# A change to a kernel

A Trainium2 kernel in raw Bass. Each change is traced through the code before it is run; then its result is given, and at the end why.

## The inputs

From the reference program:

~~~python
kernel_name = 'mk_adaln_attn_ffn_d1_seqx_r8_6647e6'
~~~

The reference program's inputs, by name, type and shape:

~~~text
x: float32 [4, 256, 128]
fside_Bx1x1024x16_0: float32 [4, 1, 128, 16]
cond_1024: float32 [4, 128]
L0_cond_W: float32 [128, 128]
L0_cond_fc_bias: float32 [128]
L0_attn_Wq: float32 [128, 1024]
L0_attn_Wkv: float32 [128, 2048]
L0_attn_Wo: float32 [1024, 128]
L0_attn_bo: float32 [128]
L0_attn_rel_emb: float32 [129, 64]
L0_cond2_W_z: float32 [128, 128]
L0_cond2_U_z: float32 [128, 128]
L0_cond2_C_z: float32 [128, 128]
L0_cond2_b_z: float32 [128]
L0_cond2_W_r: float32 [128, 128]
L0_cond2_U_r: float32 [128, 128]
L0_cond2_C_r: float32 [128, 128]
L0_cond2_b_r: float32 [128]
L0_cond2_W: float32 [128, 128]
L0_cond2_U: float32 [128, 128]
L0_cond2_C: float32 [128, 128]
L0_cond2_b: float32 [128]
L0_ffn_gate_w: float32 [8, 128]
L0_ffn_w_gate: float32 [8, 64, 128]
L0_ffn_w_up: float32 [8, 64, 128]
L0_ffn_w_down: float32 [8, 128, 64]
~~~

## The kernel

This version passes the check below.

~~~python
from contextlib import ExitStack
import concourse.bass as bass
from concourse import mybir
F32 = mybir.dt.float32
F16 = mybir.dt.float16
BF16 = mybir.dt.bfloat16
U32 = mybir.dt.uint32
ALU = mybir.AluOpType
ACT = mybir.ActivationFunctionType
AX_X = mybir.AxisListType.X
B, T, D = 4, 256, 128
RANK = 16
HEADS, DH = 16, 64
PAIRS = HEADS // 2
INNER = HEADS * DH
POS = 64
CH = 64
NCH = T // CH
GROUPS = NCH * B
RW = 2 * T - 1
EW = T + CH - 1
SCALE = DH ** -0.5
EXPERTS, HID = 8, 64
LOWEST = 3.0e38
SPLIT = 4096.0
UNROLL = 8
TOK = 128
STEPS_TILE = TOK // B
def build(nc, x, side, cond, w_cond, fc_bias, wq, wkv, wo, bo, rel,
          w_z, u_z, c_z, b_z, w_r, u_r, c_r, b_r, w_c, u_c, c_c, b_c,
          gate_w, w_gate, w_up, w_down, out):
    with ExitStack() as ctx:
        def sb(name, shape, dt=F32):
            return ctx.enter_context(nc.sbuf_tensor(name, shape, dt))
        def sem(name):
            return ctx.enter_context(nc.semaphore(name))
        bank = [ctx.enter_context(nc.psum_tensor(f"bank{i}", [128, 512], F32)) for i in range(8)]
        skew = nc.dram_tensor("skew", (PAIRS, 128, EW), F32, kind="Internal").ap()
        ident = sb("ident", [128, 128])
        flip = sb("flip", [128, 128])
        ones4 = sb("ones4", [128, 4])
        x_nat = sb("x_nat", [128, B * T // 128, D])
        f_nat = sb("f_nat", [128, B, RANK])
        cond_nat = sb("cond_nat", [B, D])
        w_nat = sb("w_nat", [128, D])
        rel_nat = sb("rel_nat", [128, 2, DH])
        rel_end = sb("rel_end", [128, 2])
        cols = sb("cols", [128, 5])
        wq_sb = sb("wq_sb", [128, INNER])
        wkv_sb = sb("wkv_sb", [128, 2 * INNER])
        wo_sb = sb("wo_sb", [128, PAIRS, D])
        wx = sb("wx", [128, 3, D])
        wu = sb("wu", [128, 3, D])
        wc = sb("wc", [128, 3, D])
        gate_nat = sb("gate_nat", [EXPERTS, D])
        ffn_nat = sb("ffn_nat", [128, 3, 512])
        xT = sb("xT", [128, B * T])
        wT = sb("wT", [128, D])
        condT = sb("condT", [128, B])
        ybias = sb("ybias", [128, B])
        fT = sb("fT", [RANK, B, 128])
        mix = sb("mix", [128, B, D])
        yT = sb("yT", [128, B * T])
        kT = sb("kT", [128, B, PAIRS, T])
        qT = sb("qT", [128, NCH, B, PAIRS, CH])
        v_sb = sb("v_sb", [128, B, PAIRS, 2, 128])
        rext = sb("rext", [128, RW + 1])
        vbias = sb("vbias", [128, 3, B])
        ffnT = sb("ffnT", [128, 3, 512])
        gateT = sb("gateT", [128, EXPERTS])
        qa = sb("qa", [128, 2, 128])
        qb = sb("qb", [128, 2, 128])
        e_sb = sb("e_sb", [128, 4, EW])
        pos = sb("pos", [128, PAIRS, T])
        s_sb = sb("s_sb", [128, 2, T])
        p_sb = sb("p_sb", [128, 2, T])
        pt_sb = sb("pt_sb", [128, 2, T])
        nmax = sb("nmax", [128, PAIRS])
        rsum = sb("rsum", [128, PAIRS])
        rinv = sb("rinv", [128, PAIRS])
        o_sb = sb("o_sb", [128, PAIRS, DH])
        oT = sb("oT", [128, PAIRS, CH])
        x1T = sb("x1T", [128, T, B])
        up32 = sb("up32", [128, D])
        parts = sb("parts", [128, 3, 3, D], BF16)
        uw = sb("uw", [128, 3, 2, 2, 3, D], BF16)
        st = {n: sb(n, [128, 2, B], dt) for n, dt in (
            ("tr", F32), ("tz", F32), ("hh", F32), ("d", F32), ("d8", F32), ("q1", F16), ("q8", F32), ("q2", F16),
            ("b1", F16), ("b8", F32), ("b2", F16), ("z8", F32), ("g1", F16), ("g8", F32), ("g2", F16))}
        hist = x_nat[:, :, :].rearrange("p a d -> p (a d)").rearrange("p (t b) -> p t b", b=B)
        hs = sb("hs", [128, B, STEPS_TILE])
        xs = sb("xs", [128, B, STEPS_TILE])
        lg = sb("lg", [128, EXPERTS])
        top = sb("top", [128, 8])
        idx = sb("idx", [128, 8], U32)
        idxf = sb("idxf", [128, 1])
        rw = sb("rw", [128, 1])
        rw2 = sb("rw2", [128, 1])
        pad = sb("pad", [128, 4])
        iota = sb("iota", [128, EXPERTS])
        mask = sb("mask", [128, EXPERTS])
        gm = sb("gm", [128, EXPERTS, HID])
        um = sb("um", [128, EXPERTS, HID])
        th = sb("th", [128, EXPERTS, HID])
        sg, act_h = th, um
        aT = sb("aT", [128, 4, 128])
        y_out = sb("y_out", [128, D])
        ld = {n: sem(f"ld_{n}") for n in ("x", "cond", "rel", "w", "att", "gru", "ffn")}
        consts = sem("consts")
        setup_pe = sem("setup_pe")
        setup_act = sem("setup_act")
        setup_dve = sem("setup_dve")
        dve_self = sem("dve_self")
        kqv_pe, kqv_act, kqv_dve = sem("kqv_pe"), sem("kqv_act"), sem("kqv_dve")
        qa_ready, qb_ready = sem("qa_ready"), sem("qb_ready")
        qr_done, e_ready = sem("qr_done"), sem("e_ready")
        e_stored = [sem(f"e_stored{u}") for u in range(PAIRS)]
        pos_in = [sem(f"pos_in{u}") for u in range(PAIRS)]
        qk_done, s_ready, p_ready = sem("qk_done"), sem("s_ready"), sem("p_ready")
        t_done, pt_ready, pv_done, o_ready = sem("t_done"), sem("pt_ready"), sem("pv_done"), sem("o_ready")
        rinv_ready = sem("rinv_ready")
        ot_done, oT_ready, wo_done, x1_ready = sem("ot_done"), sem("oT_ready"), sem("wo_done"), sem("x1_ready")
        u_self = sem("u_self")
        gru_init = sem("gru_init")
        xp_done = sem("xp_done")
        r_pre, z_pre, c_pre = sem("r_pre"), sem("z_pre"), sem("c_pre")
        tr_ok, tz_ok, hh_ok = sem("tr_ok"), sem("tz_ok"), sem("hh_ok")
        q1_ok, q8_ok, q2_ok = sem("q1_ok"), sem("q8_ok"), sem("q2_ok")
        b1_ok, b8_ok, b2_ok, z8_ok = sem("b1_ok"), sem("b8_ok"), sem("b2_ok"), sem("z8_ok")
        g1_ok, g8_ok, g2_ok, d8_ok, d_ok = sem("g1_ok"), sem("g8_ok"), sem("g2_ok"), sem("d8_ok"), sem("d_ok")
        hist_ok = sem("hist_ok")
        hs_ok, lg_done, gu_done, th_ok = sem("hs_ok"), sem("lg_done"), sem("gu_done"), sem("th_ok")
        rwt_ok, fdve, at_done, aT_ok, y_done, y_ok = (sem("rwt_ok"), sem("fdve"), sem("at_done"), sem("aT_ok"),
                                                      sem("y_done"), sem("y_ok"))
        act_free = sem("act_free")
        stored = sem("stored")
        block = ctx.enter_context(nc.Block())
        col = lambda v: v.rearrange("(p a) -> p a", a=1)
        def kqv_out(item, src, copy):
            kind, a, s = item
            if kind == "k":
                return copy(kT[:, 2 * s:2 * s + 2, a, :], src[:, :].rearrange("p (b n) -> p b n", b=2))
            if kind == "q":
                return copy(qT[:, :, 2 * s:2 * s + 2, a, :], src[:, :].rearrange("p (b c n) -> p c b n", b=2, c=NCH))
            return copy(v_sb[:, a // 2, 4 * s:4 * s + 4, a % 2, :], src[:, :].rearrange("p (h d) -> p h d", h=4))
        @block.sync
        def _(sp):
            sp.dma_start(x_nat[:, :, :], x.rearrange("b (a p) d -> p (b a) d", p=128)).then_inc(ld["x"], 16)
            sp.dma_start(f_nat[:, :, :], side.rearrange("b a p r -> p (b a) r")).then_inc(ld["cond"], 16)
            sp.dma_start(cond_nat[:, :], cond).then_inc(ld["cond"], 16)
            sp.dma_start(w_nat[:, :], w_cond).then_inc(ld["cond"], 16)
            for k, vec in enumerate((fc_bias, bo, b_r, b_z, b_c)):
                sp.dma_start(cols[:, k:k + 1], col(vec)).then_inc(ld["cond"], 16)
            for e in range(2):
                sp.dma_start(rel_nat[:, e, :], rel[0:128, :]).then_inc(ld["rel"], 16)
                sp.dma_start(rel_end[e * DH:(e + 1) * DH, 0:1], rel[2 * POS:2 * POS + 1, :].rearrange("a d -> d a")).then_inc(ld["rel"], 16)
                sp.dma_start(rel_end[e * DH:(e + 1) * DH, 1:2], rel[0:1, :].rearrange("a d -> d a")).then_inc(ld["rel"], 16)
            def skew_unit(g, u):
                sp.wait_ge(e_ready, g * PAIRS + u + 1)
                sp.dma_start(skew[u], e_sb[:, u % 4, :]).then_inc(e_stored[u], 16)
            def unskew_unit(g, u):
                sp.wait_ge(e_stored[u], g * 16 + 16)
                for e in range(2):
                    src = skew[u, e * CH:(e + 1) * CH, :].copy()
                    src = bass.AP(tensor=src.tensor, offset=src.offset + CH - 1, ap=[[EW - 1, CH], [1, T]])
                    sp.dma_start(pos[e * CH:(e + 1) * CH, u, :], src).then_inc(pos_in[u], 16)
            def skew_group(g):
                for u in range(PAIRS + 1):
                    if u < PAIRS:
                        skew_unit(g, u)
                    if u:
                        unskew_unit(g, u - 1)
            skew_group(0)
            with sp.Fori(0, GROUPS - 1) as i:
                skew_group(i + 1)
            with sp.Fori(0, B * T // TOK) as i:
                row = sp.snap(i * STEPS_TILE)
                sp.wait_ge(y_ok, i + 1)
                for b in range(B):
                    sp.dma_start(out[b, bass.ds(row, STEPS_TILE), :],
                                 y_out[b * STEPS_TILE:(b + 1) * STEPS_TILE, :]).then_inc(stored, 16)
            sp.wait_ge(stored, 16 * B * B * T // TOK)
        @block.gpsimd
        def _(pool):
            pool.memset(ident[:, :], 0.0).then_inc(consts, 1)
            pool.memset(flip[:, :], 0.0).then_inc(consts, 1)
            pool.memset(qa[:, :, :], 0.0).then_inc(consts, 1)
            pool.memset(qb[:, :, :], 0.0).then_inc(consts, 1)
            for e in range(EXPERTS):
                pool.memset(iota[:, e:e + 1], float(e))
            pool.memset(rext[:, :], 0.0).then_inc(consts, 1)
            pool.wait_ge(consts, 5)
            pool.affine_select(out=ident[:, :], in_=ident[:, :], compare_op=ALU.not_equal, fill=1.0,
                               base=0, pattern=[[-1, 128]], channel_multiplier=1).then_inc(consts, 1)
            pool.affine_select(out=flip[:, :], in_=flip[:, :], compare_op=ALU.not_equal, fill=1.0,
                               base=-127, pattern=[[1, 128]], channel_multiplier=1).then_inc(consts, 1)
            def stage(dst, ready, used, g, u, first):
                n = g * PAIRS + u
                if not (first and u < 2):
                    pool.wait_ge(used, n - 1)
                for e in range(2):
                    h = slice(e * DH, (e + 1) * DH)
                    ins = pool.tensor_copy(dst[h, u % 2, e * CH:(e + 1) * CH], qT2[h, bass.ds(n * CH, CH)])
                ins.then_inc(ready, 1)
            qT2 = qT[:, :, :, :, :].rearrange("p c b h n -> p (c b h n)")
            pool.wait_ge(kqv_act, KQV_ACT)
            pool.wait_ge(kqv_dve, KQV_DVE)
            for u in range(PAIRS):
                stage(qa, qa_ready, qr_done, 0, u, True)
            def both(i, u):
                stage(qa, qa_ready, qr_done, i + 1, u, False)
            for u in range(PAIRS):
                both(0, u)
                stage(qb, qb_ready, qk_done, 0, u, True)
            with pool.Fori(1, GROUPS - 1) as i:
                for u in range(PAIRS):
                    both(i, u)
                    stage(qb, qb_ready, qk_done, i, u, False)
            for u in range(PAIRS):
                stage(qb, qb_ready, qk_done, GROUPS - 1, u, False)
            with pool.Fori(0, T // UNROLL) as i:
                for k in range(UNROLL):
                    pool.wait_ge(d_ok, i * UNROLL + k + 2)
                    pool.tensor_copy(hist[:, bass.ds(i * UNROLL + k, 1), :], st["d"][:, k % 2:k % 2 + 1, :]).then_inc(hist_ok, 1)
        @block.tensor
        def _(pe):
            mm = pe.matmul
            pe.wait_ge(consts, 7)
            pe.wait_ge(ld["x"], 16)
            for s in range(2):
                for k in range(4):
                    ins = pe.transpose(bank[s][:, k * 128:(k + 1) * 128], x_nat[:, s * 4 + k, :], ident[:, :])
                ins.then_inc(setup_pe, 1)
            pe.wait_ge(ld["cond"], 128)
            pe.transpose(bank[2][:, 0:128], w_nat[:, :], ident[:, :])
            pe.transpose(bank[2][:, 128:128 + B], cond_nat[:, :], ident[0:B, 0:B]).then_inc(setup_pe, 1)
            for b in range(B):
                ins = pe.transpose(bank[3][0:RANK, b * 128:(b + 1) * 128], f_nat[:, b, :], ident[:, :])
            ins.then_inc(setup_pe, 1)
            pe.wait_ge(ld["rel"], 96)
            pe.transpose(bank[4][:, 0:128], rel_nat[:, :, :].rearrange("p a d -> p (a d)"), flip[:, :]).then_inc(setup_pe, 1)
            pe.wait_ge(setup_act, 2)
            for b in range(B):
                ins = mm(bank[5][:, b * 128:(b + 1) * 128], fT[:, b, :], fT[:, b, :], start=True, stop=True)
            ins.then_inc(setup_pe, 1)
            pe.wait_ge(setup_dve, 5)
            pe.wait_ge(setup_act, 3)
            for b in range(B):
                mm(bank[7 - b][:, 0:T], mix[:, b, :], xT[:, b * T:(b + 1) * T],
                   start=True, stop=True).then_inc(setup_pe, 1)
            pe.wait_ge(ld["ffn"], 64)
            for j in range(3):
                for k in range(4):
                    ins = pe.transpose(bank[j][:, k * 128:(k + 1) * 128], ffn_nat[:, j, k * 128:(k + 1) * 128], ident[:, :])
                ins.then_inc(setup_pe, 1)
            pe.wait_ge(ld["gru"], 144)
            pe.transpose(bank[3][:, 0:EXPERTS], gate_nat[:, :], ident[0:EXPERTS, 0:EXPERTS])
            for k in range(3):
                ins = mm(bank[3][:, 16 + 4 * k:20 + 4 * k], wc[:, k, :], condT[:, :], start=True, stop=True)
            ins.then_inc(setup_pe, 1)
            pe.wait_ge(ld["att"], 48)
            pe.wait_ge(setup_act, 7)
            pe.wait_ge(setup_dve, SETUP_DVE)
            pe.wait_ge(setup_act, SETUP_ACT)
            for n, (kind, a, s) in enumerate(KQV):
                if n >= 8:
                    pe.wait_ge(*((kqv_act, n // 2 - 3) if n % 2 == 0 else (kqv_dve, (n - 1) // 2 - 3)))
                half = slice(s * 512, (s + 1) * 512)
                if kind == "k":
                    ins = mm(bank[n % 8][:, :], wkv_sb[:, a * 128:(a + 1) * 128], yT[:, half], start=True, stop=True)
                elif kind == "q":
                    ins = mm(bank[n % 8][:, :], wq_sb[:, a * 128:(a + 1) * 128], yT[:, half], start=True, stop=True)
                else:
                    ins = mm(bank[n % 8][:, :], yT[:, a * 128:(a + 1) * 128], wkv_sb[:, INNER + s * 512:INNER + (s + 1) * 512],
                             start=True, stop=True)
                ins.then_inc(kqv_pe, 1)
            kT2 = kT[:, :, :, :].rearrange("p b h n -> p (b h n)")
            v2 = v_sb[:, :, :, :, :].rearrange("p b h r d -> p (b h r d)")
            def positions(g, u, first):
                n = g * PAIRS + u
                pe.wait_ge(qa_ready, n + 1)
                if not (first and u < 2):
                    pe.wait_ge(e_ready, n - 1)
                mm(bank[u % 2][:, 0:EW], qa[:, u % 2, :], rext[:, bass.ds(T - CH - (g // B) * CH, EW)],
                   start=True, stop=True).then_inc(qr_done, 1)
            def scores(g, u, first):
                n = g * PAIRS + u
                pe.wait_ge(qb_ready, n + 1)
                if not (first and u < 2):
                    pe.wait_ge(s_ready, n - 1)
                mm(bank[2 + u % 2][:, 0:T], qb[:, u % 2, :], kT2[:, bass.ds(((g % B) * PAIRS + u) * T, T)],
                   start=True, stop=True).then_inc(qk_done, 1)
            def transpose_p(g, u, first):
                n = g * PAIRS + u
                pe.wait_ge(p_ready, n + 1)
                if not (first and u < 2):
                    pe.wait_ge(o_ready, n - 1)
                for r in range(2):
                    ins = pe.transpose(bank[4 + u % 2][:, r * 128:(r + 1) * 128], p_sb[:, u % 2, r * 128:(r + 1) * 128], ident[:, :])
                ins.then_inc(t_done, 1)
            def values(g, u):
                n = g * PAIRS + u
                pe.wait_ge(pt_ready, n + 1)
                for r in range(2):
                    ins = mm(bank[4 + u % 2][:, T:T + 128], pt_sb[:, u % 2, r * 128:(r + 1) * 128],
                             v2[:, bass.ds((((g % B) * PAIRS + u) * 2 + r) * 128, 128)], start=(r == 0), stop=(r == 1))
                ins.then_inc(pv_done, 1)
            def project(g):
                pe.wait_ge(o_ready, g * PAIRS + PAIRS)
                for u in range(0, PAIRS, 2):
                    ins = pe.transpose(bank[6][:, u * 64:u * 64 + 128], o_sb[:, u:u + 2, :].rearrange("p u d -> p (u d)"), ident[:, :])
                ins.then_inc(ot_done, 1)
                pe.wait_ge(oT_ready, g * 4 + 4)
                for u in range(PAIRS):
                    ins = mm(bank[7][:, 0:CH], wo_sb[:, u, :], oT[:, u, :], start=(u == 0), stop=(u == PAIRS - 1))
                ins.then_inc(wo_done, 1)
            def group(g, ahead, first):
                for u in range(PAIRS + 2):
                    if u < PAIRS:
                        if ahead:
                            positions(g + 1, u, False)
                        scores(g, u, first)
                    if 1 <= u <= PAIRS:
                        transpose_p(g, u - 1, first)
                    if u >= 2:
                        values(g, u - 2)
                if not first:
                    pe.wait_ge(x1_ready, g)
                project(g)
            pe.wait_ge(kqv_act, KQV_ACT)
            pe.wait_ge(kqv_dve, KQV_DVE)
            for u in range(PAIRS):
                positions(0, u, True)
            group(0, True, True)
            with pe.Fori(1, GROUPS - 1) as i:
                group(i, True, False)
            group(GROUPS - 1, False, False)
            x1f = x1T[:, :, :].rearrange("p t b -> p (t b)")
            pe.wait_ge(x1_ready, GROUPS)
            pe.wait_ge(gru_init, 6)
            with pe.Fori(0, 2) as c:
                pe.wait_ge(hh_ok, c * 128)
                for k in range(3):
                    mm(bank[k][:, :], wx[:, k, :], x1f[:, bass.ds(c * 512, 512)], start=True, stop=True)
                    mm(bank[k][:, :], ident[:, :], vbias[:, k:k + 1, :].broadcast_to([128, 128, B]), start=False, stop=True,
                       skip_group_check=True)
                with pe.Fori(0, 128 // UNROLL) as i:
                    for k in range(UNROLL):
                        t = c * 128 + i * UNROLL + k
                        w = bass.ds((i * UNROLL + k) * B, B)
                        now, before = k % 2, 1 - k % 2
                        def product(gate, use, low, operand):
                            for j in range(3):
                                last = mm(bank[gate][:, w], uw[:, gate, use, low, j, :], operand, start=False, stop=True,
                                          skip_group_check=True)
                            return last
                        if True:
                            pe.wait_ge(b1_ok, t + 1)
                            product(0, 1, 0, st["b1"][:, before, :])
                            product(1, 1, 0, st["b1"][:, before, :])
                            pe.wait_ge(b2_ok, t + 1)
                            product(0, 1, 1, st["b2"][:, before, :])
                            product(1, 1, 1, st["b2"][:, before, :])
                        pe.wait_ge(g1_ok, t + 1)
                        product(0, 0, 0, st["g1"][:, before, :])
                        product(1, 0, 0, st["g1"][:, before, :])
                        pe.wait_ge(g2_ok, t + 1)
                        product(0, 0, 1, st["g2"][:, before, :]).then_inc(r_pre, 1)
                        product(1, 0, 1, st["g2"][:, before, :]).then_inc(z_pre, 1)
                        pe.wait_ge(q1_ok, t + 1)
                        product(2, 0, 0, st["q1"][:, now, :])
                        pe.wait_ge(q2_ok, t + 1)
                        product(2, 0, 1, st["q2"][:, now, :]).then_inc(c_pre, 1)
            pe.wait_ge(hh_ok, T)
            with pe.Fori(0, B * T // TOK) as i:
                hflat = hs[:, :, :].rearrange("p b t -> p (b t)")
                pe.wait_ge(hs_ok, i + 1)
                pe.wait_ge(fdve, i * FD)
                mm(bank[3][:, 0:EXPERTS], hflat, gateT[:, :], start=True, stop=True).then_inc(lg_done, 1)
                mm(bank[4][:, :], hflat, ffnT[:, 0, :], start=True, stop=True).then_inc(gu_done, 1)
                mm(bank[5][:, :], hflat, ffnT[:, 1, :], start=True, stop=True).then_inc(gu_done, 1)
                mm(bank[6][:, 0:D], xs[:, :, :].rearrange("p b t -> p (b t)"), ident[:, :], start=True, stop=False)
                pe.wait_ge(fdve, i * FD + FD - 1)
                for k in range(4):
                    ins = pe.transpose(bank[7][:, k * 128:(k + 1) * 128],
                                       act_h[:, 2 * k:2 * k + 2, :].rearrange("p e n -> p (e n)"), ident[:, :])
                ins.then_inc(at_done, 1)
                pe.wait_ge(aT_ok, i + 1)
                for k in range(4):
                    ins = mm(bank[6][:, 0:D], aT[:, k, :], ffnT[:, 2, k * 128:(k + 1) * 128], start=False, stop=(k == 3))
                ins.then_inc(y_done, 1)
        @block.scalar
        def _(act):
            act.dma_start(wkv_sb[:, :], wkv).then_inc(ld["att"], 16)
            act.dma_start(wq_sb[:, :], wq).then_inc(ld["att"], 16)
            act.dma_start(wo_sb[:, :, :], wo.rearrange("(u p) d -> p u d", p=128)).then_inc(ld["att"], 16)
            for k, (w_, u_, c_) in enumerate(((w_r, u_r, c_r), (w_z, u_z, c_z), (w_c, u_c, c_c))):
                act.dma_start(wx[:, k, :], w_).then_inc(ld["gru"], 16)
                act.dma_start(wu[:, k, :], u_).then_inc(ld["gru"], 16)
                act.dma_start(wc[:, k, :], c_).then_inc(ld["gru"], 16)
            act.dma_start(gate_nat[:, :], gate_w).then_inc(ld["ffn"], 16)
            for j, w_ in enumerate((w_gate, w_up)):
                act.dma_start(ffn_nat[:, j, :].rearrange("p (a d) -> p a d", a=4),
                              w_.rearrange("e n d -> (e n) d").rearrange("(a p) d -> p a d", p=128)).then_inc(ld["ffn"], 16)
            act.dma_start(ffn_nat[:, 2, :].rearrange("p (e n) -> p e n", e=EXPERTS),
                          w_down.rearrange("e d n -> d e n")).then_inc(ld["ffn"], 16)
            cp = lambda o, i: act.activation(o, i, ACT.Copy)
            act.wait_ge(setup_pe, 3)
            cp(wT[:, :], bank[2][:, 0:128]).then_inc(setup_act, 1)
            act.wait_ge(setup_pe, 4)
            cp(fT[:, :, :].rearrange("p b n -> p (b n)"), bank[3][0:RANK, :]).then_inc(setup_act, 1)
            act.wait_ge(setup_pe, 5)
            cp(rext[:, T - POS:T + POS], bank[4][:, 0:128]).then_inc(setup_act, 1)
            act.wait_ge(setup_dve, 3)
            for b in range(B):
                act.wait_ge(setup_pe, 7 + b)
                act.activation(yT[:, b * T:(b + 1) * T], bank[7 - b][:, 0:T], ACT.Gelu,
                               bias=ybias[:, b:b + 1]).then_inc(setup_act, 1)
            for j in range(3):
                act.wait_ge(setup_pe, 11 + j)
                cp(ffnT[:, j, :], bank[j][:, :]).then_inc(setup_act, 1)
            for n, item in enumerate(KQV):
                if n % 2 == 0:
                    act.wait_ge(kqv_pe, n + 1)
                    kqv_out(item, bank[n % 8], cp).then_inc(kqv_act, 1)
            def move_e(g, u, first):
                n = g * PAIRS + u
                act.wait_ge(qr_done, n + 1)
                if not (first and u < 4):
                    act.wait_ge(e_stored[(u - 4) % PAIRS], 16 * g + (16 if u >= 4 else 0))
                cp(e_sb[:, u % 4, :], bank[u % 2][:, 0:EW]).then_inc(e_ready, 1)
            def exps(g, u, first):
                n = g * PAIRS + u
                act.wait_ge(s_ready, n + 1)
                if not (first and u < 2):
                    act.wait_ge(t_done, n - 1)
                act.activation(p_sb[:, u % 2, :], s_sb[:, u % 2, :], ACT.Exp, bias=nmax[:, u:u + 1], scale=-1.0,
                               accum_out=rsum[:, u:u + 1]).then_inc(p_ready, 1)
            def project(g):
                act.wait_ge(ot_done, g + 1)
                for odd in range(2):
                    for e in range(2):
                        cp(oT[e * DH:(e + 1) * DH, odd::2, :],
                           bank[6][odd * DH:(odd + 1) * DH, :].rearrange("p (u n) -> p u n", u=4)[:, :, e * CH:(e + 1) * CH]).then_inc(oT_ready, 1)
            def group(g, ahead, first):
                for u in range(PAIRS):
                    exps(g, u, first)
                    if ahead:
                        move_e(g + 1, u, False)
                project(g)
            for u in range(PAIRS):
                move_e(0, u, True)
            group(0, True, True)
            with act.Fori(1, GROUPS - 1) as i:
                group(i, True, False)
            group(GROUPS - 1, False, False)
            with act.Fori(0, 2) as c:
                with act.Fori(0, 128 // UNROLL) as i:
                    for k in range(UNROLL):
                        t = c * 128 + i * UNROLL + k
                        w = bass.ds((i * UNROLL + k) * B, B)
                        now = k % 2
                        act.wait_ge(r_pre, t + 1)
                        act.activation(st["tr"][:, now, :], bank[0][:, w], ACT.Tanh, scale=0.5).then_inc(tr_ok, 1)
                        act.wait_ge(z_pre, t + 1)
                        act.activation(st["tz"][:, now, :], bank[1][:, w], ACT.Tanh, scale=0.5).then_inc(tz_ok, 1)
                        act.wait_ge(c_pre, t + 1)
                        act.activation(st["hh"][:, now, :], bank[2][:, w], ACT.Tanh).then_inc(hh_ok, 1)
            with act.Fori(0, B * T // TOK) as i:
                act.wait_ge(hist_ok, i * STEPS_TILE + STEPS_TILE)
                act.wait_ge(y_done, i)
                act.activation(hs[:, :, :], hist[:, bass.ds(i * STEPS_TILE, STEPS_TILE), :].rearrange("p t b -> p b t"),
                               ACT.Copy, scale=0.5)
                cp(xs[:, :, :], x1T[:, bass.ds(i * STEPS_TILE, STEPS_TILE), :].rearrange("p t b -> p b t")).then_inc(hs_ok, 1)
                act.wait_ge(fdve, i * FD + 2)
                act.activation(rw[:, :], top[:, 0:1], ACT.Tanh, scale=0.5).then_inc(rwt_ok, 1)
                act.wait_ge(fdve, i * FD + 7)
                act.activation(th[:, :, :], gm[:, :, :], ACT.Tanh, scale=0.5).then_inc(th_ok, 1)
                act.wait_ge(at_done, i + 1)
                cp(aT[:, :, :].rearrange("p a n -> p (a n)"), bank[7][:, :]).then_inc(aT_ok, 1)
        @block.vector
        def _(dve):
            cp = dve.tensor_copy
            count = [0]
            def link(ins):
                count[0] += 1
                ins.then_inc(dve_self, 1)
                dve.wait_ge(dve_self, count[0])
            dve.wait_ge(setup_pe, 1)
            cp(xT[:, 0:512], bank[0][:, :]).then_inc(setup_dve, 1)
            dve.wait_ge(setup_pe, 3)
            cp(xT[:, 512:1024], bank[1][:, :])
            dve.wait_ge(setup_act, 1)
            cp(condT[:, :], bank[2][:, 128:128 + B]).then_inc(setup_dve, 1)
            dve.wait_ge(setup_dve, 2)
            dve.tensor_scalar(ybias[:, :], condT[:, :], cols[:, 0:1], None, ALU.add).then_inc(setup_dve, 1)
            dve.wait_ge(setup_pe, 6)
            dve.wait_ge(setup_act, 1)
            for b in range(B):
                ins = dve.scalar_tensor_tensor(mix[:, b, :], bank[5][:, b * 128:(b + 1) * 128], 1.0 / (D * RANK), wT[:, :],
                                               ALU.mult, ALU.add)
            ins.then_inc(setup_dve, 2)
            dve.wait_ge(consts, 5)
            dve.tensor_scalar(rext[:, 0:T - POS], rext[:, 0:T - POS], rel_end[:, 0:1], None, ALU.add).then_inc(setup_dve, 1)
            dve.tensor_scalar(rext[:, T + POS:RW], rext[:, T + POS:RW], rel_end[:, 1:2], None, ALU.add).then_inc(setup_dve, 1)
            dve.wait_ge(setup_pe, 14)
            cp(gateT[:, :], bank[3][:, 0:EXPERTS]).then_inc(setup_dve, 1)
            for k in range(3):
                dve.tensor_scalar(vbias[:, k, :], bank[3][:, 16 + 4 * k:20 + 4 * k], cols[:, 2 + k:3 + k], None,
                                  ALU.add).then_inc(setup_dve, 1)
            for n, item in enumerate(KQV):
                if n % 2 == 1:
                    dve.wait_ge(kqv_pe, n + 1)
                    kqv_out(item, bank[n % 8], cp).then_inc(kqv_dve, 1)
            for k in range(3):
                link(cp(parts[:, k, 0, :], wu[:, k, :]))
                link(dve.tensor_tensor(up32[:, :], wu[:, k, :], parts[:, k, 0, :], ALU.subtract))
                link(cp(parts[:, k, 1, :], up32[:, :]))
                link(dve.tensor_tensor(parts[:, k, 2, :], up32[:, :], parts[:, k, 1, :], ALU.subtract))
                for use, s in enumerate((0.5, -0.25) if k < 2 else (0.25,)):
                    for low in range(2):
                        ins = dve.tensor_scalar(uw[:, k, use, low, :, :], parts[:, k, :, :], s / SPLIT ** low, None, ALU.mult)
            ins.then_inc(gru_init, 1)
            def scores(g, u, first):
                n = g * PAIRS + u
                dve.wait_ge(qk_done, n + 1)
                dve.wait_ge(pos_in[u], 32 * g + 32)
                if not (first and u < 2):
                    dve.wait_ge(p_ready, n - 1)
                dve.memset(pad[:, u % 2:u % 2 + 1], 0.0)
                dve.tensor_tensor_reduce(out=s_sb[:, u % 2, :], in0=bank[2 + u % 2][:, 0:T], in1=pos[:, u, :], scale=-SCALE,
                                         scalar=LOWEST, op0=ALU.add, op1=ALU.min, accum_out=nmax[:, u:u + 1]).then_inc(s_ready, 1)
            def move_pt(g, u, first):
                n = g * PAIRS + u
                dve.wait_ge(t_done, n + 1)
                if not (first and u < 2):
                    dve.wait_ge(pv_done, n - 1)
                cp(pt_sb[:, u % 2, :], bank[4 + u % 2][:, 0:T]).then_inc(pt_ready, 1)
                dve.reciprocal(rinv[:, u:u + 1], rsum[:, u:u + 1]).then_inc(rinv_ready, 1)
            def normalize(g, u, first):
                n = g * PAIRS + u
                dve.wait_ge(pv_done, n + 1)
                dve.wait_ge(rinv_ready, n + 1)
                if u == 0 and not first:
                    dve.wait_ge(ot_done, g)
                for e in range(2):
                    h = slice(e * CH, (e + 1) * CH)
                    ins = dve.tensor_scalar(o_sb[h, u, :], bank[4 + u % 2][h, T + e * DH:T + (e + 1) * DH], rinv[h, u:u + 1],
                                            None, ALU.mult)
                ins.then_inc(o_ready, 1)
            def group(g, first):
                for u in range(PAIRS + 2):
                    if u < PAIRS:
                        scores(g, u, first)
                    if 1 <= u <= PAIRS:
                        move_pt(g, u - 1, first)
                    if u >= 2:
                        normalize(g, u - 2, first)
                dve.wait_ge(wo_done, g + 1)
                dve.scalar_tensor_tensor(x1f[:, bass.DynSlice((g // B) * CH * B + g % B, CH, B)], bank[7][:, 0:CH], cols[:, 1:2],
                                         xT[:, bass.ds((g % B) * T + (g // B) * CH, CH)], ALU.add, ALU.add).then_inc(x1_ready, 1)
            x1f = x1T[:, :, :].rearrange("p t b -> p (t b)")
            group(0, True)
            with dve.Fori(1, GROUPS) as i:
                group(i, False)
            for n in ("d", "d8"):
                dve.memset(st[n][:, 1, :], 0.0).then_inc(gru_init, 1)
            for n, s in (("b1", b1_ok), ("b2", b2_ok), ("g1", g1_ok), ("g2", g2_ok)):
                dve.memset(st[n][:, 1, :], 0.0).then_inc(s, 1)
            dve.memset(st["b8"][:, 1, :], 0.0).then_inc(gru_init, 3)
            dve.wait_ge(gru_init, 6)
            dve.memset(st["z8"][:, 1, :], 0.0).then_inc(d_ok, 1)
            def split(part, full, low_out, now, full_ok, low_ok):
                pass
            with dve.Fori(0, T // UNROLL) as i:
                for k in range(UNROLL):
                    t = i * UNROLL + k
                    now, before = k % 2, 1 - k % 2
                    s = {n: a[:, now, :] for n, a in st.items()}
                    prev = {n: a[:, before, :] for n, a in st.items()}
                    stt = dve.scalar_tensor_tensor
                    dve.wait_ge(d_ok, t + 1)
                    dve.wait_ge(tr_ok, t + 1)
                    dve.wait_ge(c_pre, t)
                    stt(s["q1"], s["tr"], 1.0, prev["d"], ALU.add, ALU.mult).then_inc(q1_ok, 1)
                    stt(s["q8"], s["tr"], 1.0, prev["d8"], ALU.add, ALU.mult).then_inc(q8_ok, 1)
                    dve.wait_ge(q8_ok, t + 1)
                    stt(s["q2"], s["q1"], -SPLIT, s["q8"], ALU.mult, ALU.add).then_inc(q2_ok, 1)
                    dve.wait_ge(tz_ok, t + 1)
                    stt(s["b1"], s["tz"], -1.0, prev["d"], ALU.add, ALU.mult).then_inc(b1_ok, 1)
                    stt(s["b8"], s["tz"], -1.0, prev["d8"], ALU.add, ALU.mult).then_inc(b8_ok, 1)
                    dve.tensor_scalar(s["z8"], s["tz"], 1.0, SPLIT, ALU.add, ALU.mult).then_inc(z8_ok, 1)
                    dve.wait_ge(b8_ok, t + 1)
                    stt(s["b2"], s["b1"], -SPLIT, s["b8"], ALU.mult, ALU.add).then_inc(b2_ok, 1)
                    dve.wait_ge(hh_ok, t + 1)
                    dve.wait_ge(z8_ok, t + 1)
                    stt(s["g1"], s["tz"], 1.0, s["hh"], ALU.add, ALU.mult).then_inc(g1_ok, 1)
                    dve.tensor_tensor(s["g8"], s["z8"], s["hh"], ALU.mult).then_inc(g8_ok, 1)
                    dve.wait_ge(g8_ok, t + 1)
                    stt(s["g2"], s["g1"], -SPLIT, s["g8"], ALU.mult, ALU.add).then_inc(g2_ok, 1)
                    stt(s["d8"], s["b8"], -0.5, s["g8"], ALU.mult, ALU.add).then_inc(d8_ok, 1)
                    dve.wait_ge(d8_ok, t + 1)
                    dve.wait_ge(hist_ok, t)
                    dve.tensor_scalar(s["d"], s["d8"], 1.0 / SPLIT, None, ALU.mult).then_inc(d_ok, 1)
            with dve.Fori(0, B * T // TOK) as i:
                n = [0]
                def step(ins, wait=True):
                    n[0] += 1
                    ins.then_inc(fdve, 1)
                    if wait:
                        dve.wait_ge(fdve, i * FD + n[0])
                dve.wait_ge(lg_done, i + 1)
                step(cp(lg[:, :], bank[3][:, 0:EXPERTS]))
                dve.memset(pad[:, 2:3], 0.0)
                step(dve.max(top[:, :], lg[:, :]))
                dve.memset(pad[:, 3:4], 0.0)
                step(dve.max_index(idx[:, :], top[:, :], lg[:, :]))
                step(cp(idxf[:, :], idx[:, 0:1]))
                dve.wait_ge(rwt_ok, i + 1)
                step(dve.tensor_scalar(rw2[:, :], rw[:, :], 0.5, 0.5, ALU.mult, ALU.add))
                step(dve.tensor_scalar(mask[:, :], iota[:, :], idxf[:, :], rw2[:, :], ALU.is_equal, ALU.mult))
                dve.wait_ge(gu_done, 2 * i + 2)
                m3 = mask[:, :].unsqueeze(2).broadcast_to([128, EXPERTS, HID])
                pre = lambda k: bank[k][:, :].rearrange("p (e n) -> p e n", e=EXPERTS)
                step(dve.tensor_tensor(gm[:, :, :], pre(4), m3, ALU.mult))
                step(dve.tensor_tensor(um[:, :, :], pre(5), m3, ALU.mult))
                dve.wait_ge(th_ok, i + 1)
                step(dve.scalar_tensor_tensor(sg[:, :, :], th[:, :, :], 1.0, gm[:, :, :], ALU.add, ALU.mult))
                step(dve.scalar_tensor_tensor(act_h[:, :, :], sg[:, :, :], 0.5, um[:, :, :], ALU.mult, ALU.mult))
                assert n[0] == FD - 1
                dve.wait_ge(y_done, i + 1)
                dve.wait_ge(stored, i * 16 * B)
                ins = cp(y_out[:, :], bank[6][:, 0:D])
                step(ins)
                dve.wait_ge(fdve, i * FD + FD)
                dve.memset(idxf[:, :], 0.0).then_inc(y_ok, 1)
KQV = [("q", a, s) for a in range(PAIRS) for s in range(2)] + [("k", a, s) for a in range(PAIRS) for s in range(2)] \
    + [("v", a, s) for a in range(B * T // 128) for s in range(2)]
KQV_ACT = (len(KQV) + 1) // 2
KQV_DVE = len(KQV) // 2
SETUP_ACT = 10
SETUP_DVE = 11
FD = 11
_INS = ['x', 'fside_Bx1x1024x16_0', 'cond_1024', 'L0_cond_W', 'L0_cond_fc_bias', 'L0_attn_Wq', 'L0_attn_Wkv', 'L0_attn_Wo',
        'L0_attn_bo', 'L0_attn_rel_emb', 'L0_cond2_W_z', 'L0_cond2_U_z', 'L0_cond2_C_z', 'L0_cond2_b_z', 'L0_cond2_W_r',
        'L0_cond2_U_r', 'L0_cond2_C_r', 'L0_cond2_b_r', 'L0_cond2_W', 'L0_cond2_U', 'L0_cond2_C', 'L0_cond2_b',
        'L0_ffn_gate_w', 'L0_ffn_w_gate', 'L0_ffn_w_up', 'L0_ffn_w_down']
def kernel(**inputs):
    import numpy as _np
    import concourse.bacc as _bacc
    from concourse import mybir as _mybir
    from concourse.bass_utils import run_bass_kernel_spmd as _run
    nc = _bacc.Bacc("TRN2", target_bir_lowering=False, num_devices=1)
    arrays, args = {}, []
    for name in _INS:
        a = _np.ascontiguousarray(inputs[name])
        arrays[f"in_{name}"] = a
        args.append(nc.dram_tensor(f"in_{name}", a.shape, _mybir.dt.from_np(a.dtype), kind="ExternalInput").ap())
    out = nc.dram_tensor("out", (B, T, D), _mybir.dt.float32, kind="ExternalOutput").ap()
    build(nc, *args, out)
    r = _run(nc, [arrays], core_ids=[0])
    return r.results[0]["out"]
~~~

## The check

Each version is built for the chip and then run in the instruction-level simulator with its race detector on. The run must end, and the outputs must be finite and agree with the reference within bounds. A version can fail by a data race, a semaphore race, a deadlock, NaN or inf, wrong values, a read of memory that it has not written, or a refusal by the build. The simulator fills memory that was never written with NaN and refuses most reads of bytes that still belong to an earlier tile.

## Change 1, to the kernel above

~~~diff
--- before.py
+++ after.py
@@ -97,6 +97,7 @@
         rw = sb("rw", [128, 1])
         rw2 = sb("rw2", [128, 1])
         pad = sb("pad", [128, 4])
+        hist_pad = sb("hist_pad", [128, 1])
         iota = sb("iota", [128, EXPERTS])
         mask = sb("mask", [128, EXPERTS])
         gm = sb("gm", [128, EXPERTS, HID])
@@ -189,6 +190,7 @@
             for e in range(EXPERTS):
                 pool.memset(iota[:, e:e + 1], float(e))
             pool.memset(rext[:, :], 0.0).then_inc(consts, 1)
+            pool.memset(hist_pad[:, :], 0.0).then_inc(hist_ok, 2)
             pool.wait_ge(consts, 5)
             pool.affine_select(out=ident[:, :], in_=ident[:, :], compare_op=ALU.not_equal, fill=1.0,
                                base=0, pattern=[[-1, 128]], channel_multiplier=1).then_inc(consts, 1)
@@ -339,7 +341,7 @@
             pe.wait_ge(x1_ready, GROUPS)
             pe.wait_ge(gru_init, 6)
             with pe.Fori(0, 2) as c:
-                pe.wait_ge(hh_ok, c * 128)
+                pe.wait_ge(g1_ok, c * 128 + 1)
                 for k in range(3):
                     mm(bank[k][:, :], wx[:, k, :], x1f[:, bass.ds(c * 512, 512)], start=True, stop=True)
                     mm(bank[k][:, :], ident[:, :], vbias[:, k:k + 1, :].broadcast_to([128, 128, B]), start=False, stop=True,
@@ -354,13 +356,12 @@
                                 last = mm(bank[gate][:, w], uw[:, gate, use, low, j, :], operand, start=False, stop=True,
                                           skip_group_check=True)
                             return last
-                        if True:
-                            pe.wait_ge(b1_ok, t + 1)
-                            product(0, 1, 0, st["b1"][:, before, :])
-                            product(1, 1, 0, st["b1"][:, before, :])
-                            pe.wait_ge(b2_ok, t + 1)
-                            product(0, 1, 1, st["b2"][:, before, :])
-                            product(1, 1, 1, st["b2"][:, before, :])
+                        pe.wait_ge(b1_ok, t + 1)
+                        product(0, 1, 0, st["b1"][:, before, :])
+                        product(1, 1, 0, st["b1"][:, before, :])
+                        pe.wait_ge(b2_ok, t + 1)
+                        product(0, 1, 1, st["b2"][:, before, :])
+                        product(1, 1, 1, st["b2"][:, before, :])
                         pe.wait_ge(g1_ok, t + 1)
                         product(0, 0, 0, st["g1"][:, before, :])
                         product(1, 0, 0, st["g1"][:, before, :])
@@ -372,10 +373,11 @@
                         pe.wait_ge(q2_ok, t + 1)
                         product(2, 0, 1, st["q2"][:, now, :]).then_inc(c_pre, 1)
             pe.wait_ge(hh_ok, T)
-            with pe.Fori(0, B * T // TOK) as i:
+            def tile(i, first):
                 hflat = hs[:, :, :].rearrange("p b t -> p (b t)")
                 pe.wait_ge(hs_ok, i + 1)
-                pe.wait_ge(fdve, i * FD)
+                if not first:
+                    pe.wait_ge(fdve, i * FD)
                 mm(bank[3][:, 0:EXPERTS], hflat, gateT[:, :], start=True, stop=True).then_inc(lg_done, 1)
                 mm(bank[4][:, :], hflat, ffnT[:, 0, :], start=True, stop=True).then_inc(gu_done, 1)
                 mm(bank[5][:, :], hflat, ffnT[:, 1, :], start=True, stop=True).then_inc(gu_done, 1)
@@ -389,6 +391,9 @@
                 for k in range(4):
                     ins = mm(bank[6][:, 0:D], aT[:, k, :], ffnT[:, 2, k * 128:(k + 1) * 128], start=False, stop=(k == 3))
                 ins.then_inc(y_done, 1)
+            tile(0, True)
+            with pe.Fori(1, B * T // TOK) as i:
+                tile(i, False)
         @block.scalar
         def _(act):
             act.dma_start(wkv_sb[:, :], wkv).then_inc(ld["att"], 16)
@@ -466,9 +471,10 @@
                         act.activation(st["tz"][:, now, :], bank[1][:, w], ACT.Tanh, scale=0.5).then_inc(tz_ok, 1)
                         act.wait_ge(c_pre, t + 1)
                         act.activation(st["hh"][:, now, :], bank[2][:, w], ACT.Tanh).then_inc(hh_ok, 1)
-            with act.Fori(0, B * T // TOK) as i:
-                act.wait_ge(hist_ok, i * STEPS_TILE + STEPS_TILE)
-                act.wait_ge(y_done, i)
+            def tile(i, first):
+                act.wait_ge(hist_ok, i * STEPS_TILE + STEPS_TILE + 2)
+                if not first:
+                    act.wait_ge(y_done, i)
                 act.activation(hs[:, :, :], hist[:, bass.ds(i * STEPS_TILE, STEPS_TILE), :].rearrange("p t b -> p b t"),
                                ACT.Copy, scale=0.5)
                 cp(xs[:, :, :], x1T[:, bass.ds(i * STEPS_TILE, STEPS_TILE), :].rearrange("p t b -> p b t")).then_inc(hs_ok, 1)
@@ -478,6 +484,9 @@
                 act.activation(th[:, :, :], gm[:, :, :], ACT.Tanh, scale=0.5).then_inc(th_ok, 1)
                 act.wait_ge(at_done, i + 1)
                 cp(aT[:, :, :].rearrange("p a n -> p (a n)"), bank[7][:, :]).then_inc(aT_ok, 1)
+            tile(0, True)
+            with act.Fori(1, B * T // TOK) as i:
+                tile(i, False)
         @block.vector
         def _(dve):
             cp = dve.tensor_copy
@@ -570,8 +579,6 @@
             dve.memset(st["b8"][:, 1, :], 0.0).then_inc(gru_init, 3)
             dve.wait_ge(gru_init, 6)
             dve.memset(st["z8"][:, 1, :], 0.0).then_inc(d_ok, 1)
-            def split(part, full, low_out, now, full_ok, low_ok):
-                pass
             with dve.Fori(0, T // UNROLL) as i:
                 for k in range(UNROLL):
                     t = i * UNROLL + k
@@ -581,7 +588,6 @@
                     stt = dve.scalar_tensor_tensor
                     dve.wait_ge(d_ok, t + 1)
                     dve.wait_ge(tr_ok, t + 1)
-                    dve.wait_ge(c_pre, t)
                     stt(s["q1"], s["tr"], 1.0, prev["d"], ALU.add, ALU.mult).then_inc(q1_ok, 1)
                     stt(s["q8"], s["tr"], 1.0, prev["d8"], ALU.add, ALU.mult).then_inc(q8_ok, 1)
                     dve.wait_ge(q8_ok, t + 1)
@@ -600,9 +606,9 @@
                     stt(s["g2"], s["g1"], -SPLIT, s["g8"], ALU.mult, ALU.add).then_inc(g2_ok, 1)
                     stt(s["d8"], s["b8"], -0.5, s["g8"], ALU.mult, ALU.add).then_inc(d8_ok, 1)
                     dve.wait_ge(d8_ok, t + 1)
-                    dve.wait_ge(hist_ok, t)
+                    dve.wait_ge(hist_ok, t + 1)
                     dve.tensor_scalar(s["d"], s["d8"], 1.0 / SPLIT, None, ALU.mult).then_inc(d_ok, 1)
-            with dve.Fori(0, B * T // TOK) as i:
+            def tile(i, first):
                 n = [0]
                 def step(ins, wait=True):
                     n[0] += 1
@@ -629,11 +635,15 @@
                 step(dve.scalar_tensor_tensor(act_h[:, :, :], sg[:, :, :], 0.5, um[:, :, :], ALU.mult, ALU.mult))
                 assert n[0] == FD - 1
                 dve.wait_ge(y_done, i + 1)
-                dve.wait_ge(stored, i * 16 * B)
+                if not first:
+                    dve.wait_ge(stored, i * 16 * B)
                 ins = cp(y_out[:, :], bank[6][:, 0:D])
                 step(ins)
                 dve.wait_ge(fdve, i * FD + FD)
                 dve.memset(idxf[:, :], 0.0).then_inc(y_ok, 1)
+            tile(0, True)
+            with dve.Fori(1, B * T // TOK) as i:
+                tile(i, False)
 KQV = [("q", a, s) for a in range(PAIRS) for s in range(2)] + [("k", a, s) for a in range(PAIRS) for s in range(2)] \
     + [("v", a, s) for a in range(B * T // 128) for s in range(2)]
 KQV_ACT = (len(KQV) + 1) // 2
~~~

### Trace

1. Hunks in order.
   - New SBUF `hist_pad` [128,1] F32.
   - GpSimd: `memset(hist_pad).then_inc(hist_ok, 2)` between the `rext` memset and the consts wait.
   - TensorE: the outer GRU wait becomes `g1_ok, c * 128 + 1` instead of `hh_ok, c * 128`; it guards banks 0 to 2.
   - TensorE: `if True:` is unwrapped.
   - TensorE, ScalarE, VectorE: the FFN loop body becomes `tile(i, first)`, with trip 0 peeled and `Fori(1, 8)`. Peeled waits: `fdve`, `y_done`, `stored`.
   - ScalarE: the `hist_ok` threshold gains 2.
   - VectorE: the empty `split` goes; `wait_ge(c_pre, t)` goes; `hist_ok, t` becomes `hist_ok, t + 1`.

2. `hist_pad`. Nobody reads it; one GpSimd memset writes it in SBUF, legal for that engine. It costs 4 bytes per partition. The large buffers (98304 for kT, qT and v_sb together, 16384 for the attention weights, 12288 for the FFN pair, 9216 for `uw`, and the rest) come to about 206,000 bytes, against about 208 KiB usable by the Trainium skill's SBUF page. There is room.

3. `hist_ok` counts. The memset gives 2, and the copy of step t brings it to t+3. Can the copy of step 0 increment before the memset? Both are on GpSimd; the copy waits `d_ok >= 2`, which needs VectorE to finish step 0. VectorE's step 0 itself waits `hist_ok >= 1` before writing `d`, and only the memset can supply that. So the memset's increment precedes every copy, by a semaphore chain and not merely by queue order. No wait can be met by a different mix of increments: value v >= 3 always means v-2 copies.

4. VectorE `dve.wait_ge(hist_ok, t + 1)`. It guards the write of `st["d"]` slot t%2, last read on GpSimd by the copy of step t-2, `hist[...] <- st["d"][:, k % 2:k % 2 + 1, :]`.
   - t=0: need 1, have 2.
   - t=1: need 2, have 2; slot 1 was zeroed by VectorE, and GpSimd has not read it.
   - t=2: need 3, meaning the copy of step 0 is done; slot 0 is free.
   - t=128: need 129, meaning 127 copies, steps 0 to 126; slot 0 was read by step 126.
   - t=255: need 256, meaning 254 copies, steps 0 to 253; slot 1 was read by step 253.
   The old wait was one step stronger; the new one is exact. Does GpSimd then lose data? The copy of t waits `d_ok >= t + 2`, and slot t%2 is next overwritten at t+2, which requires count t+3, that copy. Closed. `d_ok` starts with 1 from the z8 memset, so t+2 names step t.

5. Could VectorE deadlock? GpSimd reaches its history loop after staging; those copies wait only `d_ok`, which the prior step supplies. At t=1 no copy is needed, and at t=2 the copy of step 0 needs `d_ok` 2, already given. No cycle.

6. ScalarE `hist_ok >= i*32 + 34`. Tile 0: 34 = 2 + 32 copies, steps 0 to 31, exactly the rows read. Tile 4: 162 = 2 + 160. Tile 7: 258 = 2 + 256, the final total. Reached without excess and never early.

7. Removed `wait_ge(c_pre, t)`. It ordered the writes of `q1` and `q2` slot t%2 after TensorE's reads at step t-2, `product(2, 0, 0, st["q1"][:, now, :])`, and so on. What remains? At step t-1 VectorE ran `wait_ge(hh_ok, t)`. ScalarE increments `hh_ok` for step t-1 only after `wait_ge(c_pre, t)`. TensorE increments `c_pre` on the last q2 product of step t-1, and matmuls complete in program order per the Trainium skill's TensorE page. So at step t even the step t-1 reads are finished. For t=2, `hh_ok >= 2` was waited for in step 1, implying `c_pre >= 2`, steps 0 and 1 done. For t=0 and t=1 the slots have no reader yet. The removed wait was implied. `q8` is read only by VectorE itself.

8. TensorE `wait_ge(g1_ok, c*128 + 1)`. For c=0 it needs 1: the initial memset of g1 gives 1, before VectorE's `gru_init` wait. For c=1 it needs 129 = 1 + 128 steps, so g1 of step 127. That instruction follows `wait_ge(hh_ok, 128)` on VectorE, so ScalarE's reads of bank 2, and of banks 0 and 1 before it on its strictly FIFO queue, have ended. The rewritten banks are free of readers. Does VectorE reach step 127's g1 without TensorE's c=1 work? It needs `r_pre`, `z_pre`, `c_pre` of step 127, all issued in c=0. No deadlock.
   For c=0 the old wait was on 0 and ordered nothing; `x1_ready >= GROUPS` still stands above it.

9. The unwrapped `if True:` leaves the same instructions in the same order. `split` was never called.

10. Peeled tiles. Trip 0 drops `fdve >= 0`, `y_done >= 0` and `stored >= 0`, all empty waits. Each engine executes 1 + 7 = 8 tiles; the sync queue still loops 8 times with `y_ok, i + 1`. With i=0 the waits are `hs_ok 1`, `fdve 10`, `aT_ok 1` on TensorE; `hist_ok 34`, `fdve 2`, `fdve 7`, `at_done 1` on ScalarE; `lg_done 1`, `rwt_ok 1`, `gu_done 2`, `th_ok 1`, `y_done 1`, `fdve 11` on VectorE, besides the `fdve` wait in each `step`. `n = [0]` is remade per call, so the assert of 10 holds in both traces. `bass.ds(0, 32)` takes an integer as the `group(0, ...)` calls do.
   Trip 1: TensorE waits `fdve 11`, ScalarE `y_done 1`, VectorE `stored 64` = one tile's four stores. Trip 7: 77, 7, 448. The `first` guard drops nothing from trips 1 to 7.

11. Weighing. The riskiest access is VectorE's rewrite of `st["d"]` one copy earlier than before, closed by `hist_ok, t + 1` with the offset of 2; next the `q1` rewrite, closed by `wait_ge(hh_ok, t + 1)` of the preceding step. No fault was found, so the forecast is that the version passes.

Verdict before the run: it passes the check (chance of passing: 94 in 100).

### Result

The version passed the check.

## Why change 1 passed

A near version failed with a data race:

~~~text
RaceCondition: Serialization hazard (Pool instruction with Q7 core 0 writing SBUF partitions 64-79 then Pool instruction with Q7 core 4 writing SBUF partitions 64-79): the earlier instruction is Pool instruction #532 and engine Pool is only synchronized with Pool instructions through #528 when the current instruction issues; two Q7 cores both reading, or both writing, the same 16 SBUF partitions at the same time can corrupt data and hang the Pool engine (seen on trn2 hardware). Make the Pool engine wait for the earlier instruction's completion before it issues the current one.
Earlier instruction:
[cut]
~~~

From that version to this one:

~~~diff
--- before.py
+++ after.py
@@ -98,4 +98,5 @@
         rw2 = sb("rw2", [128, 1])
         pad = sb("pad", [128, 4])
+        hist_pad = sb("hist_pad", [128, 1])
         iota = sb("iota", [128, EXPERTS])
         mask = sb("mask", [128, EXPERTS])
@@ -190,4 +191,5 @@
                 pool.memset(iota[:, e:e + 1], float(e))
             pool.memset(rext[:, :], 0.0).then_inc(consts, 1)
+            pool.memset(hist_pad[:, :], 0.0).then_inc(hist_ok, 2)
             pool.wait_ge(consts, 5)
             pool.affine_select(out=ident[:, :], in_=ident[:, :], compare_op=ALU.not_equal, fill=1.0,
@@ -219,5 +221,4 @@
             for u in range(PAIRS):
                 stage(qb, qb_ready, qk_done, GROUPS - 1, u, False)
-            pool.memset(pad[:, 2:3], 0.0).then_inc(hist_ok, 2)
             with pool.Fori(0, T // UNROLL) as i:
                 for k in range(UNROLL):
~~~

The easiest place to break was the GpSimd line `pool.memset(hist_pad[:, :], 0.0).then_inc(hist_ok, 2)`, by where it stands among its neighbours. Here it follows the `rext` memset and precedes the `affine_select` calls. All start at partition 0 and span 128 partitions, so core 4 serves 64-79 in each, in its own order.

The near version put its memset on `pad` straight after the last `stage(qb, ...)` loop, with no wait between. The second copy of each stage starts at partition 64, so there core 0 writes 64-79. The memset starts at 0, so its core 4 writes 64-79. The message reports exactly that pairing, and synchronization only through #528 when #532 was the earlier instruction. The cut text hides #532; it is likely a `stage` copy with `e = 1`.

The rule, that two unordered Pool instructions must not have different cores write the same 16 partitions, comes from the message. The Trainium skill's GPSIMD page supports its premise: consecutive Pool instructions are no barrier between cores.

The remaining map changes on shared partitions, at the first stage and at the first `hist` copy, follow waits. The first stage follows `pool.wait_ge(kqv_act, KQV_ACT)`, which depends through TensorE on `consts` reaching 7. The first `hist` copy follows `d_ok`, which depends on TensorE having consumed every staged `qb`.

The trace in hindsight. The pass was forecast, but the deciding step is missing. Step 2 calls the memset "legal for that engine" without comparing its cores with those of its Pool neighbours, and step 11 names "VectorE's rewrite" as the riskiest access.

The SBUF total is 206,124 bytes; 34, 162 and 258 match `hist_ok`; step 255 needs 254 copies; 129 means g1 of step 127; trip 7 waits on 77, 7 and 448.

Steps 3, 4, 7, 8 and 10 close the semaphore, slot and bank risks, and the simulator pass agrees with them. No step rests on left-out lines. Behaviour on a chip was not run.

To carry over. When a GpSimd instruction is added or moved, compare its operand's start partition with those of the Pool instructions before and after it. Where the starts differ and the same partitions are written, look for a wait that covers the earlier one.
